# Router tail of the fused attention and expert kernel: last batch's transposes moved to idle score banks, four-deep X1T, table and padding moves

A Trainium2 kernel in raw Bass, reviewed for correctness before it was run.

## The reference

~~~python
import numpy as np
import jax
import jax.numpy as jnp
def _softmax(x, axis=-1):
    return jax.nn.softmax(x, axis=axis)
def _gelu(x):
    return jax.nn.gelu(x, approximate=True)
def _silu(x):
    return jax.nn.silu(x)
def _sigmoid(x):
    return jax.nn.sigmoid(x)
def _layernorm(x, axis=-1, eps=1e-05):
    m = jnp.mean(x, axis=axis, keepdims=True)
    v = jnp.var(x, axis=axis, keepdims=True)
    return (x - m) / jnp.sqrt(v + eps)
def _scatter_add(tgt, idx, src, axis=0):
    return tgt.at[idx].add(src)
def _segment_sum(src, seg, n):
    return jax.ops.segment_sum(src, seg, n)
kernel_name = 'mk_xattn_ffn_d1_seqx_r8_43a415'
def setup_inputs(seed: int=0):
    np.random.seed(seed)
    _w = jnp.asarray
    def _rec_inputs():
        import jax
        import jax.numpy as jnp
        _rk = jax.random.key(seed)
        x = -0.0002928 + 1 * jax.random.normal(jax.random.fold_in(_rk, 1), (128, 64, 128), jnp.float32)
        _lenS = 64 - jax.random.randint(jax.random.fold_in(_rk, 7), (128,), 0, max(1, 64 // 4) + 1, jnp.int32)
        _lenS2 = 64 - jax.random.randint(jax.random.fold_in(_rk, 8), (128,), 0, max(1, 64 // 4) + 1, jnp.int32)
        _ctx_1024P = jax.random.normal(jax.random.fold_in(_rk, 11), (128, 16, 128), jnp.float32)
        _ctx_1024c = jax.random.dirichlet(jax.random.fold_in(_rk, 511), 0.3 * jnp.ones((16,), jnp.float32), (128, 64))
        _ctx_1024t = jnp.einsum('bsk,bkd->bsd', _ctx_1024c, _ctx_1024P)
        _ctx_1024t = _ctx_1024t * jax.lax.rsqrt(jnp.mean(jnp.square(_ctx_1024t)) + 1e-12) * 0.953939
        ctx_1024 = -1.39393e-06 + 0.999914 * (_ctx_1024t + 0.3 * jax.random.normal(jax.random.fold_in(_rk, 611), (128, 64, 128), jnp.float32))
        return (x, ctx_1024)
    x, ctx_1024 = _rec_inputs()
    def _L0_xattn_setup():
        import jax, jax.numpy as jnp
        import numpy as np
        D_MODEL = 128
        NUM_HEADS = 16
        D_K = D_MODEL // NUM_HEADS
        def _split_heads(x, B, S):
            return x.reshape(B, S, NUM_HEADS, D_K).transpose(0, 2, 1, 3)
        key = jax.random.key(seed)
        ks = jax.random.split(key, 12)
        B, S, D = (2, 256, D_MODEL)
        s = 1.0 / np.sqrt(D)
        inp = {'Q': jax.random.normal(ks[0], (B, S, D), jnp.float32), 'K': jax.random.normal(ks[1], (B, S, D), jnp.float32), 'V': jax.random.normal(ks[2], (B, S, D), jnp.float32), 'Wq': jax.random.normal(ks[3], (D, D), jnp.float32) * s, 'bq': jax.random.normal(ks[4], (D,), jnp.float32) * s, 'Wk': jax.random.normal(ks[5], (D, D), jnp.float32) * s, 'bk': jax.random.normal(ks[6], (D,), jnp.float32) * s, 'Wv': jax.random.normal(ks[7], (D, D), jnp.float32) * s, 'bv': jax.random.normal(ks[8], (D,), jnp.float32) * s, 'Wo': jax.random.normal(ks[9], (D, D), jnp.float32) * s, 'bo': jax.random.normal(ks[10], (D,), jnp.float32) * s}
        return inp
    _L0_xattn_all = _L0_xattn_setup()
    _L0_xattn_in = {k: v for k, v in _L0_xattn_all.items() if k in ('Wq', 'bq', 'Wk', 'bk', 'Wv', 'bv', 'Wo', 'bo')}
    del _L0_xattn_all
    def _L0_ffn_setup():
        import jax, jax.numpy as jnp
        import numpy as np
        D_MODEL, D_FF, N_EXP = (128, 512, 8)
        key = jax.random.key(seed)
        ks = jax.random.split(key, 8)
        s = lambda fan_in: 1.0 / np.sqrt(fan_in)
        x = jax.random.normal(ks[0], (4, 256, D_MODEL), dtype=jnp.float32)
        Wr = jax.random.uniform(ks[1], (N_EXP, D_MODEL), jnp.float32, -s(D_MODEL), s(D_MODEL))
        br = jax.random.uniform(ks[2], (N_EXP,), jnp.float32, -s(D_MODEL), s(D_MODEL))
        W1 = jax.random.uniform(ks[3], (N_EXP, D_FF, D_MODEL), jnp.float32, -s(D_MODEL), s(D_MODEL))
        b1 = jax.random.uniform(ks[4], (N_EXP, D_FF), jnp.float32, -s(D_MODEL), s(D_MODEL))
        W2 = jax.random.uniform(ks[5], (N_EXP, D_MODEL, D_FF), jnp.float32, -s(D_FF), s(D_FF))
        b2 = jax.random.uniform(ks[6], (N_EXP, D_MODEL), jnp.float32, -s(D_FF), s(D_FF))
        return {'x': x, 'Wr': Wr, 'br': br, 'W1': W1, 'b1': b1, 'W2': W2, 'b2': b2}
    _L0_ffn_all = _L0_ffn_setup()
    _L0_ffn_in = {k: v for k, v in _L0_ffn_all.items() if k in ('Wr', 'br', 'W1', 'b1', 'W2', 'b2')}
    del _L0_ffn_all
    return {'x': x, 'ctx_1024': ctx_1024, 'L0_xattn_Wq': _L0_xattn_in['Wq'], 'L0_xattn_bq': _L0_xattn_in['bq'], 'L0_xattn_Wk': _L0_xattn_in['Wk'], 'L0_xattn_bk': _L0_xattn_in['bk'], 'L0_xattn_Wv': _L0_xattn_in['Wv'], 'L0_xattn_bv': _L0_xattn_in['bv'], 'L0_xattn_Wo': _L0_xattn_in['Wo'], 'L0_xattn_bo': _L0_xattn_in['bo'], 'L0_ffn_Wr': _L0_ffn_in['Wr'], 'L0_ffn_br': _L0_ffn_in['br'], 'L0_ffn_W1': _L0_ffn_in['W1'], 'L0_ffn_b1': _L0_ffn_in['b1'], 'L0_ffn_W2': _L0_ffn_in['W2'], 'L0_ffn_b2': _L0_ffn_in['b2']}
def reference(x, ctx_1024, L0_xattn_Wq, L0_xattn_bq, L0_xattn_Wk, L0_xattn_bk, L0_xattn_Wv, L0_xattn_bv, L0_xattn_Wo, L0_xattn_bo, L0_ffn_Wr, L0_ffn_br, L0_ffn_W1, L0_ffn_b1, L0_ffn_W2, L0_ffn_b2):
    import jax
    import jax.numpy as jnp
    def _L0_xattn_ref(Q, K, V, Wq, bq, Wk, bk, Wv, bv, Wo, bo):
        import jax, jax.numpy as jnp
        import numpy as np
        D_MODEL = 128
        NUM_HEADS = 16
        D_K = D_MODEL // NUM_HEADS
        def _split_heads(x, B, S):
            return x.reshape(B, S, NUM_HEADS, D_K).transpose(0, 2, 1, 3)
        B, S, D = Q.shape
        q = _split_heads(Q @ Wq.T + bq, B, S)
        k = _split_heads(K @ Wk.T + bk, B, S)
        v = _split_heads(V @ Wv.T + bv, B, S)
        scale = 1.0 / np.sqrt(D_K).astype(np.float32)
        scores = jnp.einsum('bhqd,bhkd->bhqk', q, k) * scale
        probs = jax.nn.softmax(scores, axis=-1)
        out = jnp.einsum('bhqk,bhkd->bhqd', probs, v)
        out = out.transpose(0, 2, 1, 3).reshape(B, S, D)
        return out @ Wo.T + bo
    def _L0_ffn_ref(x, Wr, br, W1, b1, W2, b2):
        import jax, jax.numpy as jnp
        import numpy as np
        D_MODEL, D_FF, N_EXP = (128, 512, 8)
        B, S, D = x.shape
        xf = x.reshape(-1, D)
        logits = xf @ Wr.T + br
        expert_idx = jnp.argmax(logits, axis=-1)
        h = jax.nn.relu(jnp.einsum('td,efd->etf', xf, W1) + b1[:, None, :])
        y = jnp.einsum('etf,edf->etd', h, W2) + b2[:, None, :]
        out = y[expert_idx, jnp.arange(xf.shape[0])]
        return out.reshape(B, S, D)
    x = x + _L0_xattn_ref(_layernorm(x, axis=-1), ctx_1024, ctx_1024, L0_xattn_Wq, L0_xattn_bq, L0_xattn_Wk, L0_xattn_bk, L0_xattn_Wv, L0_xattn_bv, L0_xattn_Wo, L0_xattn_bo)
    x = x + _L0_ffn_ref(_layernorm(x, axis=-1), L0_ffn_Wr, L0_ffn_br, L0_ffn_W1, L0_ffn_b1, L0_ffn_W2, L0_ffn_b2)
    return x
_drawn_inputs = setup_inputs
def setup_inputs(seed=0):
    import zlib
    import numpy as np
    out = dict(_drawn_inputs(seed))
    spreads = {}
    factors = {'L0_xattn_bk': 8.0, 'L0_ffn_b1': 3.258}
    for name, (base, spread) in spreads.items():
        noise = np.random.default_rng([zlib.crc32(name.encode()), seed]).standard_normal(out[name].shape)
        drawn = base * np.exp(spread * noise) if base else spread * noise
        out[name] = jnp.asarray(drawn.astype(out[name].dtype))
    for name, factor in factors.items():
        out[name] = (out[name] * factor).astype(out[name].dtype)
    return out
~~~

## The kernel before

This version passed the check below.

Parts that the change does not touch are left out, as marked.

~~~python
import concourse.bass as bass
from concourse import mybir
from contextlib import ExitStack
import numpy as np
P = 128
D = 128
SEQ = 64
BATCH = 128
TOK = BATCH * SEQ
NT = TOK // P
GT = 4
NG = NT // GT
GW = GT * P
H = 16
DK = D // H
HP = H // 2
E = 8
F = 512
FC = F // P
CAP = TOK + P
NB = TOK // P + E - 1
PADS = NB - TOK // P
ROWS = E * CAP + PADS * P
KR = 4
ST = 8
NS = NT // ST
RR = 8
ID, MU, RS = D, D + 1, D + 2
RW = D + 4
WEW = F + FC + D
EPS = 1e-5
SCALE = float(1.0 / np.sqrt(np.float32(DK)))
# ... lines 33 to 58 left out
M_BN = 4
M_MOM = 11
M_INV = (15, 16)
M_SEED = 12
M_CEN = 13
M_TR = 15
M_LG = 16
M_TOP = 21
M_HOT = 22
M_RANK = 22
M_POS = 23
INV_STEPS = 12
M_XR = 24
M_OUT = M_XR + 3
RK = 2 * P + ST * E
STEPS = NT - ST + M_OUT + ST
class Step:
# ... lines 76 to 81 left out
    def turn(self, k):
        return self.it * (self.ring // k) + self.r // k + 1
    def batch(self, m):
        if self.r != m % ST:
            return None
        j = self.it - m // ST if m >= ST else self.it
        return None if isinstance(j, int) and not 0 <= j < NS else j
def need(eng, sem, value):
    if not isinstance(value, int) or value > 0:
        eng.wait_ge(sem, value)
def steps(eng, first, last, ring, body, peel=0, tail=0):
# ... lines 93 to 96 left out
    if hi - lo > 1:
        with eng.Fori(lo, hi) as it:
            for r in range(ring):
                body(Step(it, r, ring))
    else:
        hi = lo
    for n in range(hi * ring, last):
        body(Step(n // ring, n % ring, ring))
def build(nc, x, ctxT, wts, we, w2, con, pad, ids, out):
    f32, i32 = mybir.dt.float32, mybir.dt.int32
    ALU, ACT, AX = mybir.AluOpType, mybir.ActivationFunctionType, mybir.AxisListType
    x_v = x.rearrange("(t p) d -> p t d", p=P)
    rows = nc.dram_tensor("rows", (ROWS, RW), f32).ap()
    ctx = ExitStack()
    with ctx:
        def sb(name, *shape, dt=f32):
            return ctx.enter_context(nc.sbuf_tensor(name, list(shape), dt))
        def sem(name):
            return ctx.enter_context(nc.semaphore(name))
        def sems(name, n):
            return [sem(f"{name}{i}") for i in range(n)]
        X = sb("X", P, NT, RW)
        BIG = sb("BIG", P, 3 * TOK)
        QT = BIG[:, 0:TOK]
        KT = BIG[:, TOK:2 * TOK]
        V = BIG[:, 2 * TOK:3 * TOK]
        C = sb("C", P, C_END)
        ident, tri, ones = C[:, C_ID:C_ID + P], C[:, C_TRI:C_TRI + P], C[:, C_ONE:C_ONE + P]
        W = sb("W", P, W_END)
        WQ, WK, WV, WO, BV = (W[:, a:a + D] for a in (W_Q, W_K, W_V, W_O, W_BV))
        BO = W[:, W_BO:W_BO + D]
        BQK = W[:, W_BQ:W_BQ + 2]
        WR, BR = W[:, W_R:W_R + E], W[:, W_BR:W_BR + E]
        XC = sb("XC", P, ST, D)
        X1T = sb("X1T", P, 2, 2, P)
        STAT2, MS2 = sb("STAT2", P, ST, 6), sb("MS2", P, 4, ST)
        MINUS, HALF, VAR2, Y, YY = sb("MINUS", P, ST), sb("HALF", P, ST), sb("VAR2", P, ST), sb("Y", P, ST), sb("YY", P, ST)
        LG, PREF = sb("LG", P, ST, E), sb("PREF", P, ST, E)
        TOP = sb("TOP", P, ST)
        HOT = sb("HOT", P, ST + 1, E)
        XR = sb("XR", P, 4, RW)
        BASE = sb("BASE", P, E)
        POS = sb("POS", P, ST + 1, E)
        DEST = sb("DEST", P, ST)
        STAT = sb("STAT", P, GT, 6)
        MS = sb("MS", P, 4, GT)
        MV = sb("MV", P, 2, 2, GT)
        SD = sb("SD", P, 2, GT)
        RSTD = sb("RSTD", P, GT)
        QS = sb("QS", P, KR, P)
        KJ = sb("KJ", P, 2, 2, 4, SEQ)
        KM = sb("KM", P, KR, 2, H, SEQ)
        SB = sb("SB", P, 2, H * SEQ)
        MX = sb("MX", P, 2, H)
        PT = sb("PT", P, 2, HP, P)
        XN = SB[:].rearrange("p r (t d) -> p (r t) d", d=D)[:, 0:2 * GT, :].rearrange("p (r t) d -> p r t d", r=2)
        XNT = SB[:, 1, :].rearrange("p (r w) -> p r w", r=2)
        CT = PT[:].rearrange("p r (k a) d -> p (r k) (a d)", k=2)
        VP = sb("VP", P, 2, 2, HP, 32)
        RD = sb("RD", P, P)
        OT = sb("OT", P, 2, P)
        def big(at, *shape):
            n = int(np.prod(shape))
            v = BIG[:, at:at + n]
            if len(shape) == 2:
                v = v.rearrange("p (a b) -> p a b", a=shape[0])
            if len(shape) == 3:
                v = v.rearrange("p (a b c) -> p a b c", a=shape[0], b=shape[1])
            return v, at + n
        at = 0
        PADR, at = big(at, RW)
        CMP, at = big(at, NB * E)
        TE, at = big(at, 6, E)
        TB, at = big(at, 4, NB)
        WE, at = big(at, E, WEW)
        RT, at = big(at, RR, RW)
        RN, at = big(at, 4, P)
        XT, at = big(at, 2, P)
        km = KM[:].rearrange("p r b h k -> p (r b h k)")
        W2 = km[:, 0:E * F].rearrange("p (e c d) -> p e c d", e=E, c=FC)
        WS = km[:, E * F:E * F + 4 * WEW].rearrange("p (r f) -> p r f", r=4)
        HT = SB[:, 0, :].rearrange("p (r f) -> p r f", r=2)
        YO = SB[:, 1, :].rearrange("p (r d) -> p r d", r=RR)
        assert at <= 3 * TOK
        IDS = sb("IDS", P, NT, dt=i32)
        DESTI = sb("DESTI", P, ST, dt=i32)
        TABI = sb("TABI", 1, 2, NB, dt=i32)
        CNTI = sb("CNTI", 1, E, dt=i32)
        PS = ctx.enter_context(nc.psum_tensor("PS", [P, 8 * 512], f32))
        def bank(k, n=1):
            return PS[:, 512 * k:512 * (k + n)]
        con_in, w_in, ids_in, w2_in = sem("con_in"), sem("w_in"), sem("ids_in"), sem("w2_in")
        x_in, ct_in = sems("x_in", 4), sems("ct_in", 4)
        stat_done, mv_done, sd_done, rstd_done, xn_done = (sem(n) for n in ("stat_done", "mv_done", "sd_done", "rstd_done", "xn_done"))
        xt_done, xnt_ready = sem("xt_done"), sem("xnt_ready")
        q_done, k_done, v_done = sem("q_done"), sem("k_done"), sem("v_done")
        q_kept, k_kept, v_kept = sem("q_kept"), sem("k_kept"), sem("v_kept")
        bo_mm, bo_ready, xb_done = sem("bo_mm"), sem("bo_ready"), sem("xb_done")
        zeroed = sem("zeroed")
        qs_in, km_in = sems("qs_in", KR), sems("km_in", KR)
        kj_done, vp_done = sem("kj_done"), sem("vp_done")
        s_done, mx_done, sub_done, exp_done = (sem(n) for n in ("s_done", "mx_done", "sub_done", "exp_done"))
        pt_done, pt_ready, od_done, rd_done, ot_ready = (sem(n) for n in ("pt_done", "pt_ready", "od_done", "rd_done", "ot_ready"))
        wo_done, x1_done = sem("wo_done"), sem("x1_done")
        half_done, gap_done, half2, gap2 = (sem(n) for n in ("half_done", "gap_done", "half2", "gap2"))
        stat2, mv2, inv_step, xc_done, scaled = (sem(n) for n in ("stat2", "mv2", "inv_step", "xc_done", "scaled"))
        seed_step = sem("seed_step")
        id_done, xt2_done, x1t_ready = (sem(n) for n in ("id_done", "xt2_done", "x1t_ready"))
        lgp_done, lg_ready, top_done, eq_done, pref_done, best_done, hot_done = (
            sem(n) for n in ("lgp_done", "lg_ready", "top_done", "eq_done", "pref_done", "best_done", "hot_done"))
        rank_done, zero_row, pos_done, posm_done, dest_done, desti_done = (
            sem(n) for n in ("rank_done", "zero_row", "pos_done", "posm_done", "dest_done", "desti_done"))
        base_carry = sem("base_carry")
        routed, sent, xr_ready = sems("routed", 4), sem("sent"), sem("xr_ready")
        padr_in, pads_out, pad_out = sem("padr_in"), sem("pads_out"), sem("pad_out")
        cnt_ready, tab_step, tab_ready = sem("cnt_ready"), sem("tab_step"), sem("tab_ready")
        rt_in, ws_ready, y_out = sems("rt_in", RR), sem("ws_ready"), sems("y_out", RR)
        we_in, rn_done = sem("we_in"), sem("rn_done")
        bx_done, bxt_ready, h_done, hb_done, h_ready = (sem(n) for n in ("bx_done", "bxt_ready", "h_done", "hb_done", "h_ready"))
        y_done, yx_done, yo_ready = sem("y_done"), sem("yx_done"), sem("yo_ready")
        block = ctx.enter_context(nc.Block())
        @block.sync
        def _(sp):
            def load_group(s):
                def go(before):
                    if before:
                        sp.wait_ge(stat_done, s.n - 3)
                    sp.dma_start(X[:, bass.ds(s.n * GT, GT), 0:D], x_v[:, bass.ds(s.n * GT, GT), :]).then_inc(x_in[s.r], 16)
                    if isinstance(s.n, int) and s.n == 0:
                        sp.dma_start(C[:], con).then_inc(con_in, 16)
                        sp.dma_start(W[:], wts).then_inc(w_in, 16)
                        sp.dma_start(IDS[:], ids).then_inc(ids_in, 16)
                    if before:
                        sp.wait_ge(v_done, s.n - 3)
                        sp.wait_ge(k_done, s.n - 3)
                    sp.dma_start(CT[:, s.r, :], ctxT[:, bass.ds(s.n * GW, GW)]).then_inc(ct_in[s.r], 16)
                go(not isinstance(s.n, int) or s.n >= 4)
            steps(sp, 0, NG, 4, load_group, peel=4)
            sp.wait_ge(zeroed, 2)
            sp.wait_ge(q_kept, 1)
            def spread(s):
                need(sp, s_done, s.n - KR + 1)
                sp.dma_start(QS[:, s.r, :], QT[:, bass.ds(s.n * P, P)]).then_inc(qs_in[s.r], 16)
                sp.wait_ge(kj_done, s.n + 1)
                for g in range(4):
                    r = slice(32 * g, 32 * g + 32)
                    sp.dma_start(KM[r, s.r, :, 4 * g:4 * g + 4, :], KJ[r, s.r % 2]).then_inc(km_in[s.r], 16)
            for n in range(KR):
                spread(Step(0, n, KR))
            sp.wait_ge(q_kept, NG)
            steps(sp, KR, NT, KR, spread, peel=4)
            sp.wait_ge(s_done, NT)
            sp.dma_start(W2, w2).then_inc(w2_in, 16)
            sp.wait_ge(vp_done, NT)
            for r in range(KR):
                sp.wait_ge(qs_in[r], 16 * (NT // KR))
            sp.dma_start(PADR[:], pad).then_inc(padr_in, 16)
            sp.dma_start(WE[:], we).then_inc(we_in, 16)
            sp.wait_ge(padr_in, 16)
            for k in range(PADS):
                sp.dma_start(rows[E * CAP + k * P:E * CAP + (k + 1) * P, :], PADR[:]).then_inc(pads_out, 16)
            sp.wait_ge(cnt_ready, 1)
            for e in range(E // 2):
                end = sp.value_load(CNTI[0:1, e:e + 1], min_val=0, max_val=ROWS - P)
                sp.dma_start(rows[bass.ds(end, P), :], PADR[:]).then_inc(pads_out, 16)
            sp.wait_ge(tab_ready, 1)
            sp.wait_ge(pads_out, 16 * (PADS + E))
            for q in range(4):
                sp.wait_ge(routed[q], 16 * NT // 4)
            def load_block(s):
                whole = not isinstance(s.n, int)
                if whole or s.n < NB:
                    row = sp.value_load(TABI[0:1, 0, bass.ds(s.n, 1)], min_val=0, max_val=ROWS - P)
                    need(sp, y_out[s.r], 16 * s.it)
                    sp.dma_start(RT[:, s.r, :], rows[bass.ds(row, P), :]).then_inc(rt_in[s.r], 16)
            steps(sp, 0, NB, RR, load_block, peel=RR)
        @block.gpsimd
        def _(pool):
            nc.gpsimd.memset(KM[:], 0.0).then_inc(zeroed, 1)
            nc.gpsimd.memset(VP[:], 0.0).then_inc(zeroed, 1)
            pool.wait_ge(ids_in, 16)
            nc.gpsimd.tensor_copy(X[:, :, ID:ID + 1].bitcast(i32), IDS[:].unsqueeze(2)).then_inc(id_done, 1)
            nc.gpsimd.memset(X[:, :, RS + 1:RW], 0.0).then_inc(id_done, 1)
            pool.wait_ge(bo_ready, 1)
            def add_bias(s):
                pool.wait_ge(xn_done, s.n + 1)
                g = X[:, bass.ds(s.n * GT, GT), 0:D]
                nc.gpsimd.tensor_tensor(g, g, BO.unsqueeze(1).to_broadcast([P, GT, D]), ALU.add).then_inc(xb_done, 1)
            jmask = C[:, C_JM:C_JM + 4 * SEQ].rearrange("p (j k) -> p j k", j=4)
            def copies(s):
                whole = not isinstance(s.n, int)
                b2 = s.back(2)
                if whole or b2.n >= 0:
                    pool.wait_ge(km_in[b2.r % KR], 64 * b2.turn(KR))
                for b in range(2):
                    k = KT[:, bass.ds(s.n * P + SEQ * b, SEQ)].unsqueeze(1).to_broadcast([P, 4, SEQ])
                    last = nc.gpsimd.tensor_tensor(KJ[:, s.r % 2, b], k, jmask, ALU.mult)
                last.then_inc(kj_done, 1)
# ... lines 295 to 302 left out
            pool.wait_ge(id_done, 2)
            last_row, last_token = pool.to_reg(ROWS - 1), pool.to_reg(TOK - 1)
            def newton(j, first, last):
                ops = []
                for turn in range(INV_STEPS // 4):
                    end = Y[:] if turn < INV_STEPS // 4 - 1 else X[:, bass.ds(j * ST, ST), RS]
                    ops += [lambda: nc.gpsimd.tensor_tensor(YY[:], Y[:], Y[:], ALU.mult),
                            lambda: nc.gpsimd.tensor_tensor(YY[:], YY[:], HALF[:], ALU.mult),
                            lambda: nc.gpsimd.tensor_tensor(YY[:], C[:, C_1H:C_1H + ST], YY[:], ALU.subtract),
                            lambda dst=end: nc.gpsimd.tensor_tensor(dst, YY[:], Y[:], ALU.mult)]
                for k in range(first, last):
                    ops[k]().then_inc(inv_step, 1)
                    pool.wait_ge(inv_step, INV_STEPS * j + k + 1)
            def masks(s):
                whole = not isinstance(s.n, int)
                if whole or KR <= s.n < NT:
                    copies(s)
# ... lines 320 to 344 left out
                for t in range(ST):
                    j = s.batch(M_OUT + t)
                    if j is not None:
                        pool.wait_ge(xr_ready, j * ST + t + 1)
                        pool.sem_inc(sent, 1)
                        nc.gpsimd.indirect_dma_start(
                            out=rows, out_offset=bass.IndirectOffsetOnAxis(ap=DESTI[:, t:t + 1], axis=0),
                            in_=XR[:, t % 4, :], in_offset=None,
                            bounds_check=last_row, oob_is_err=False).then_inc(routed[t % 4], 16)
            steps(pool, 0, STEPS, ST, masks, peel=32, tail=STEPS - NT)
            def home(s):
                pool.wait_ge(yo_ready, s.n + 1)
                pool.sem_inc(sent, 1)
                nc.gpsimd.indirect_dma_start(
                    out=out, out_offset=bass.IndirectOffsetOnAxis(ap=RT[:, s.r, ID:ID + 1].bitcast(i32), axis=0),
                    in_=YO[:, s.r, :], in_offset=None, bounds_check=last_token, oob_is_err=False).then_inc(y_out[s.r], 16)
            steps(pool, 0, NB, RR, home)
            for r in range(RR):
                pool.wait_ge(y_out[r], 16 * len(range(r, NB, RR)))
        @block.scalar
        def _(act):
# ... lines 366 to 371 left out
            def keep(t):
                whole = not isinstance(t.n, int)
                if whole or t.n < NG:
                    root(t.n, SD[:, t.r, :], MV[:, t.r, 1, :], 2, mv_done, sd_done, rstd_done)
                if not whole and t.n < 1:
                    return
                s = t.back(1)
                act.wait_ge(xt_done, s.n + 1)
                need(act, q_done, s.n - 1)
                nc.scalar.copy(XNT[:, s.r, :], bank(s.r)).then_inc(xnt_ready, 1)
                act.wait_ge(k_done, s.n + 1)
                nc.scalar.activation(KT[:, bass.ds(s.n * GW, GW)], bank(4 + s.r), ACT.Identity, bias=BQK[:, 1:2]).then_inc(k_kept, 1)
                act.wait_ge(q_done, s.n + 1)
                nc.scalar.activation(QT[:, bass.ds(s.n * GW, GW)], bank(2 + s.r), ACT.Identity, bias=BQK[:, 0:1]).then_inc(q_kept, 1)
            steps(act, 0, NG + 1, 2, keep, peel=4, tail=1)
            def softmax(s):
                whole = not isinstance(s.n, int)
                for i in range(4):
                    j = s.batch(M_CEN + i)
                    if j is not None:
                        act.wait_ge(mv2, j + 1)
                        need(act, xt2_done, 4 * j - 3 + i)
                        for t in (2 * i, 2 * i + 1):
                            last = nc.scalar.activation(XC[:, t, :], X[:, bass.ds(j * ST + t, 1), 0:D].rearrange("p a d -> p (a d)"),
                                                        ACT.Identity, bias=MINUS[:, t:t + 1])
                        last.then_inc(xc_done, 1)
                for i in range(4):
                    j = s.batch(M_TR + 1 + i)
                    if j is not None:
                        act.wait_ge(xt2_done, 4 * j + i + 1)
                        need(act, lgp_done, 4 * j + i - 1)
                        nc.scalar.copy(X1T[:, i % 2].rearrange("p t d -> p (t d)"), bank(7)[:, 0:2 * P]).then_inc(x1t_ready, 1)
                for t in range(ST):
                    j = s.batch(M_XR + t)
                    if j is not None:
                        turn = 2 * j + t // 4
                        need(act, routed[t % 4], 16 * turn)
                        act.wait_ge(inv_step, INV_STEPS * (j + 1))
                        nc.scalar.copy(XR[:, t % 4, :], X[:, bass.ds(j * ST + t, 1), :].rearrange("p a w -> p (a w)")).then_inc(xr_ready, 1)
                if whole or s.n < NT:
                    act.wait_ge(sub_done, s.n + 1)
                    nc.scalar.activation(SB[:, s.r % 2, :], SB[:, s.r % 2, :], ACT.Exp, scale=SCALE).then_inc(exp_done, 1)
                if whole or 1 <= s.n < NT + 1:
                    b = s.back(1)
                    act.wait_ge(pt_done, b.n + 1)
                    need(act, od_done, b.n - 1)
                    nc.scalar.copy(PT[:, b.r % 2].rearrange("p a b -> p (a b)"), bank(4, 2)).then_inc(pt_ready, 1)
            steps(act, 0, STEPS, ST, softmax, peel=32, tail=STEPS - NT)
            act.wait_ge(padr_in, 16)
            act.wait_ge(cnt_ready, 1)
            for e in range(E // 2, E):
                end = act.value_load(CNTI[0:1, e:e + 1], min_val=0, max_val=ROWS - P)
                act.dma_start(rows[bass.ds(end, P), :], PADR[:]).then_inc(pads_out, 16)
            act.wait_ge(we_in, 16)
            act.wait_ge(tab_ready, 1)
            def ffn(s):
                whole = not isinstance(s.n, int)
                if whole or 1 <= s.n < NB + 1:
                    b = s.back(1)
                    act.wait_ge(bx_done, b.n + 1)
                    need(act, h_done, b.n - 1)
                    nc.scalar.copy(XT[:, b.r % 2, :], bank(b.r % 2)[:, 0:P]).then_inc(bxt_ready, 1)
                if whole or s.n < NB:
                    need(act, h_done, s.n - 3)
                    need(act, yx_done, s.n - 3)
                    ex = act.value_load(TABI[0:1, 1, bass.ds(s.n, 1)], min_val=0, max_val=E - 1)
                    nc.scalar.copy(WS[:, s.r % 4, :], WE[:, bass.ds(ex, 1), :].rearrange("p e f -> p (e f)")).then_inc(ws_ready, 1)
                if whole or s.n >= 2:
                    b = s.back(2)
                    act.wait_ge(hb_done, b.n + 1)
                    nc.scalar.activation(HT[:, b.r % 2, :], HT[:, b.r % 2, :], ACT.Relu).then_inc(h_ready, 1)
            steps(act, 0, NB + 2, RR, ffn, peel=RR, tail=2)
        @block.vector
        def _(dve):
            def moments(n, st, ms, mean, minus, var, half, gap, mv, var_read):
# ... lines 447 to 453 left out
                nc.vector.tensor_scalar(mean, ms[:, 0, :], 0.5, None, ALU.mult)
                if minus is not None:
                    nc.vector.tensor_scalar(minus, ms[:, 0, :], -0.5, None, ALU.mult)
                nc.vector.scalar_tensor_tensor(ms[:, 3, :], ms[:, 2, :], 0.25, ms[:, 2, :], ALU.mult, ALU.mult).then_inc(gap, 1)
# ... lines 458 to 464 left out
            def normalise(dst, src, mean, inv):
                return nc.vector.tensor_scalar(dst, src, mean, inv, ALU.subtract, ALU.mult)
            def stage1(s):
                whole = not isinstance(s.n, int)
                if whole or s.n < NG:
                    dve.wait_ge(x_in[s.r], 16 * (s.it + 1))
                    xg = X[:, bass.ds(s.n * GT, GT), 0:D]
# ... lines 472 to 493 left out
                dve.wait_ge(v_done, b.n + 1)
                nc.vector.tensor_copy(V[:, bass.ds(b.n * GW, GW)], bank(6 + b.r % 2)).then_inc(v_kept, 1)
            steps(dve, 0, NG + 2, 4, stage1, peel=4, tail=2)
            nc.vector.memset(HOT[:, ST, :], 0.0).then_inc(zero_row, 1)
            nc.vector.tensor_copy(BASE[:], C[:, C_BASE:C_BASE + E]).then_inc(base_carry, 1)
            def stage3_early(s):
                j = s.batch(M_TOP)
                if j is not None:
                    need(dve, dest_done, j)
                    need(dve, hot_done, j)
                    dve.wait_ge(lgp_done, 4 * j + 4)
                    dve.wait_ge(inv_step, INV_STEPS * (j + 1))
                    nc.vector.tensor_tensor(PREF[:], bank(7)[:, 2 * P:2 * P + ST * E].rearrange("p (t e) -> p t e", e=E),
                                            X[:, bass.ds(j * ST, ST), RS:RS + 1].to_broadcast([P, ST, E]), ALU.mult).then_inc(scaled, 1)
                    dve.wait_ge(scaled, j + 1)
                    nc.vector.tensor_tensor(LG[:], PREF[:], BR.unsqueeze(1).to_broadcast([P, ST, E]), ALU.add).then_inc(lg_ready, 1)
# ... lines 510 to 524 left out
                if j is not None:
# ... lines 526 to 529 left out
                    nc.vector.tensor_tensor(POS[:], bank(7)[:, RK:RK + (ST + 1) * E].rearrange("p (t e) -> p t e", e=E),
                                            BASE[:].unsqueeze(1).to_broadcast([P, ST + 1, E]), ALU.add).then_inc(pos_done, 1)
                    dve.wait_ge(pos_done, j + 1)
                    nc.vector.tensor_copy(BASE[:], POS[:, ST, :]).then_inc(base_carry, 1)
                    nc.vector.tensor_tensor(LG[:], POS[:, 0:ST, :], HOT[:, 0:ST, :], ALU.mult).then_inc(posm_done, 1)
# ... lines 535 to 537 left out
            def stage2(s):
# ... lines 539 to 545 left out
                if whole or s.n < NT:
# ... lines 547 to 552 left out
                    nc.vector.tensor_tensor(SB[:, s.r % 2].rearrange("p (h k) -> p h k", h=H), sc,
                                            MX[:, s.r % 2, :].unsqueeze(2).to_broadcast([P, H, SEQ]), ALU.subtract).then_inc(sub_done, 1)
                if whole or 2 <= s.n < NT + 2:
                    b = s.back(2)
# ... lines 557 to 592 left out
            dve.wait_ge(vp_done, NT)
            dve.wait_ge(base_carry, NS + 1)
            nc.vector.tensor_copy(CNTI[:], BASE[0:1, :]).then_inc(cnt_ready, 1)
            made = [0]
            def link(ins):
# ... lines 598 to 622 left out
            link(nc.vector.tensor_scalar(TB[0:1, 2, :], TB[0:1, 0, :], float(E - 1), None, ALU.min))
            nc.vector.tensor_copy(TABI[:, 1, :], TB[0:1, 2, :]).then_inc(tab_ready, 1)
            def ffn(s):
                whole = not isinstance(s.n, int)
# ... lines 627 to 631 left out
                if whole or 2 <= s.n < NB + 2:
# ... lines 633 to 635 left out
                    nc.vector.tensor_tensor(HT[:, b.r % 2, :].rearrange("p (c t) -> p c t", c=FC),
                                            bank(2 + b.r % 2).rearrange("p (c t) -> p c t", c=FC),
                                            WS[:, b.r % 4, F:F + FC].unsqueeze(2).to_broadcast([P, FC, P]),
                                            ALU.add).then_inc(hb_done, 1)
                if whole or s.n >= 3:
                    b = s.back(3)
                    need(dve, y_out[b.r], 16 * b.it)
# ... lines 643 to 646 left out
                    nc.vector.tensor_tensor(YO[:, b.r, :], YO[:, b.r, :], RT[:, b.r, 0:D], ALU.add).then_inc(yo_ready, 1)
            steps(dve, 0, NB + 3, RR, ffn, peel=RR, tail=3)
        @block.tensor
        def _(pe):
            pe.wait_ge(con_in, 16)
            pe.wait_ge(w_in, 16)
            nc.tensor.matmul(bank(7)[:, 0:D], BV, WO, start=True, stop=True).then_inc(bo_mm, 1)
            def stage1(s):
                whole = not isinstance(s.n, int)
                pe.wait_ge(xn_done, s.n + 1)
                need(pe, xnt_ready, s.n - 1)
                for t in range(GT):
                    last = nc.tensor.transpose(bank(s.r % 2)[:, t * P:(t + 1) * P], XN[:, s.r % 2, t, :], ident)
                last.then_inc(xt_done, 1)
                pe.wait_ge(ct_in[s.r], 16 * (s.it + 1))
                need(pe, k_kept, s.n - 1)
                nc.tensor.matmul(bank(4 + s.r % 2), WK, CT[:, s.r, :], start=True, stop=True).then_inc(k_done, 1)
                need(pe, v_kept, s.n - 1)
                if isinstance(s.n, int) and s.n == 1:
                    pe.wait_ge(bo_ready, 1)
                for b in range(2 * GT):
                    for r in range(2):
                        h = slice(SEQ * r, SEQ * r + SEQ)
                        last = nc.tensor.matmul(bank(6 + s.r % 2)[h, b * SEQ:(b + 1) * SEQ], CT[:, s.r, b * SEQ:(b + 1) * SEQ],
                                                WV[:, h], start=True, stop=True)
                last.then_inc(v_done, 1)
                pe.wait_ge(xnt_ready, s.n + 1)
                need(pe, q_kept, s.n - 1)
                nc.tensor.matmul(bank(2 + s.r % 2), WQ, XNT[:, s.r % 2, :], start=True, stop=True).then_inc(q_done, 1)
            steps(pe, 0, NG, 4, stage1, peel=4)
            pe.wait_ge(q_kept, NG)
            pe.wait_ge(v_kept, NG)
            ob = C[:, C_OB:C_OB + 64].rearrange("p (s m) -> p s m", s=2)
            def project(b):
                pe.wait_ge(ot_ready, b.n + 1)
                nc.tensor.matmul(bank(6)[:, 0:128], OT[:, b.r % 2, :], WO, start=True, stop=True).then_inc(wo_done, 1)
            def stage2(s):
                whole = not isinstance(s.n, int)
                if whole or s.n < NT:
                    pe.wait_ge(qs_in[s.r % KR], 16 * s.turn(KR))
                    pe.wait_ge(km_in[s.r % KR], 64 * s.turn(KR))
                    need(pe, sub_done, s.n - 1)
                    for half in range(2):
                        for b in range(2):
                            if half and b and (whole or s.n >= 3):
                                project(s.back(3))
                            q = QS[:, s.r % KR, SEQ * b:SEQ * b + SEQ]
                            k = KM[:, s.r % KR, b, 8 * half:8 * half + 8, :]
                            last = nc.tensor.matmul(bank(2 * (s.r % 2) + half)[SEQ * b:SEQ * b + SEQ, :], q, k, start=True, stop=True)
                    last.then_inc(s_done, 1)
                elif s.n < NT + 3:
                    project(s.back(3))
                if whole or 1 <= s.n < NT + 1:
                    b1 = s.back(1)
                    pe.wait_ge(exp_done, b1.n + 1)
                    need(pe, pt_ready, b1.n)
                    for hp in range(HP):
                        last = nc.tensor.transpose(bank(4, 2)[:, hp * P:(hp + 1) * P], SB[:, b1.r % 2, hp * P:(hp + 1) * P], ident)
                    last.then_inc(pt_done, 1)
                if whole or 2 <= s.n < NT + 2:
                    b2 = s.back(2)
                    pe.wait_ge(pt_ready, b2.n + 1)
                    pe.wait_ge(vp_done, b2.n + 1)
                    need(pe, x1_done, b2.n)
                    for b in range(2):
                        for z in range(2):
                            for c in range(4):
                                nc.tensor.matmul(bank(6)[32 * c:32 * c + 32, SEQ * b:SEQ * b + SEQ],
                                                 VP[:, b2.r % 2, b, 2 * c + z, :], PT[:, b2.r % 2, 2 * c + z, SEQ * b:SEQ * b + SEQ],
                                                 start=z == 0, stop=z == 1)
                    for z in range(2):
                        for c in range(4):
                            last = nc.tensor.matmul(bank(6)[32 * c:32 * c + 32, P:2 * P], ob[:, z, :],
                                                    PT[:, b2.r % 2, 2 * c + z, :], start=z == 0, stop=z == 1)
                    last.then_inc(od_done, 1)
                for i in range(4):
                    j = s.batch(M_LG + i)
                    if j is not None:
                        pe.wait_ge(x1t_ready, 4 * j + i + 1)
                        for t in range(2):
                            at = 2 * P + (2 * i + t) * E
                            last = nc.tensor.matmul(bank(7)[:, at:at + E], X1T[:, i % 2, t, :], WR, start=True, stop=True)
                        last.then_inc(lgp_done, 1)
                for i in range(4):
                    j = s.batch(M_TR + i)
                    if j is not None:
                        pe.wait_ge(xc_done, 4 * j + i + 1)
                        need(pe, x1t_ready, 4 * j + i)
                        if i == 0:
                            need(pe, pos_done, j)
                        for t in range(2):
                            last = nc.tensor.transpose(bank(7)[:, t * P:(t + 1) * P], XC[:, 2 * i + t, :], ident)
                        last.then_inc(xt2_done, 1)
                j = s.batch(M_RANK)
                if j is not None:
                    pe.wait_ge(hot_done, j + 1)
                    sums = bank(7)[:, RK:RK + (ST + 1) * E]
                    nc.tensor.matmul(sums, tri, HOT[:].rearrange("p t e -> p (t e)"), start=True, stop=False)
                    for t in range(ST):
                        last = nc.tensor.matmul(sums[:, (t + 1) * E:].rearrange("p (t e) -> p t e", e=E), ones,
                                                HOT[:, t:t + 1, :].to_broadcast([P, ST - t, E]), start=False, stop=t == ST - 1)
                    last.then_inc(rank_done, 1)
            pe.wait_ge(zero_row, 1)
            steps(pe, 0, STEPS, ST, stage2, peel=24, tail=STEPS - NT)
            pe.wait_ge(sub_done, NT)
            pe.wait_ge(pt_ready, NT)
            pe.wait_ge(w2_in, 16)
            pe.wait_ge(tab_ready, 1)
            def transpose_rows(s):
                whole = not isinstance(s.n, int)
                pe.wait_ge(rn_done, s.n + 1)
                need(pe, bxt_ready, s.n - 1)
                nc.tensor.transpose(bank(s.r % 2)[:, 0:P], RN[:, s.r % 4, :], ident).then_inc(bx_done, 1)
            def ffn(s):
                whole = not isinstance(s.n, int)
                if whole or s.n >= 2:
                    ex = pe.value_load(TABI[0:1, 1, bass.ds(s.back(2).n, 1)], min_val=0, max_val=E - 1)
                if whole or s.n < NB:
                    transpose_rows(s)
                if whole or 1 <= s.n < NB + 1:
                    b = s.back(1)
                    pe.wait_ge(bxt_ready, b.n + 1)
                    pe.wait_ge(ws_ready, b.n + 1)
                    need(pe, hb_done, b.n - 1)
                    for c in range(FC):
                        last = nc.tensor.matmul(bank(2 + b.r % 2)[:, c * P:(c + 1) * P], WS[:, b.r % 4, c * P:(c + 1) * P],
                                                XT[:, b.r % 2, :], start=True, stop=True)
                    last.then_inc(h_done, 1)
                if whole or s.n >= 2:
                    b = s.back(2)
                    pe.wait_ge(h_ready, b.n + 1)
                    need(pe, yx_done, b.n - 1)
                    for c in range(FC):
                        w = W2[:, bass.ds(ex, 1), c, :].rearrange("p a d -> p (a d)")
                        last = nc.tensor.matmul(bank(4 + b.r % 2)[:, 0:D], HT[:, b.r % 2, c * P:(c + 1) * P], w,
                                                start=c == 0, stop=c == FC - 1)
                    last.then_inc(y_done, 1)
            steps(pe, 0, NB + 2, RR, ffn, peel=RR, tail=2)
def kernel(x, ctx_1024, L0_xattn_Wq, L0_xattn_bq, L0_xattn_Wk, L0_xattn_bk, L0_xattn_Wv, L0_xattn_bv,
           L0_xattn_Wo, L0_xattn_bo, L0_ffn_Wr, L0_ffn_br, L0_ffn_W1, L0_ffn_b1, L0_ffn_W2, L0_ffn_b2):
# ... lines 787 to 807 left out
    args = [nc.dram_tensor("in_" + k, a.shape, mybir.dt.from_np(a.dtype), kind="ExternalInput").ap()
            for k, a in arrays.items()]
    out = nc.dram_tensor("out", (TOK, D), mybir.dt.float32, kind="ExternalOutput").ap()
# ... lines 811 to 814 left out
~~~

## The change

The change shortens the drain between the attention pipeline and the expert phase. For the last batch of eight tiles, the four feature-major transposes are issued together into PSUM banks 0 to 3, which are idle once the last scores have been consumed, and X1T grows to four slots so that the copies need not alternate. TABI moves into the dead QT part of BIG to pay for the larger X1T. All expert padding stores go to the sync queue, and the wait for the routed rows moves to just before the first block load.

~~~diff
--- before.py
+++ after.py
@@ -127,9 +127,9 @@
         BO = W[:, W_BO:W_BO + D]
         BQK = W[:, W_BQ:W_BQ + 2]
         WR, BR = W[:, W_R:W_R + E], W[:, W_BR:W_BR + E]
         XC = sb("XC", P, ST, D)
-        X1T = sb("X1T", P, 2, 2, P)
+        X1T = sb("X1T", P, 4, 2, P)
         STAT2, MS2 = sb("STAT2", P, ST, 6), sb("MS2", P, 4, ST)
         MINUS, HALF, VAR2, Y, YY = sb("MINUS", P, ST), sb("HALF", P, ST), sb("VAR2", P, ST), sb("Y", P, ST), sb("YY", P, ST)
         LG, PREF = sb("LG", P, ST, E), sb("PREF", P, ST, E)
         TOP = sb("TOP", P, ST)
@@ -167,8 +167,10 @@
         PADR, at = big(at, RW)
         CMP, at = big(at, NB * E)
         TE, at = big(at, 6, E)
         TB, at = big(at, 4, NB)
+        TABI, at = big(at, 2, NB)
+        TABI = TABI[0:1].bitcast(i32)
         WE, at = big(at, E, WEW)
         RT, at = big(at, RR, RW)
         RN, at = big(at, 4, P)
         XT, at = big(at, 2, P)
@@ -179,9 +181,8 @@
         YO = SB[:, 1, :].rearrange("p (r d) -> p r d", r=RR)
         assert at <= 3 * TOK
         IDS = sb("IDS", P, NT, dt=i32)
         DESTI = sb("DESTI", P, ST, dt=i32)
-        TABI = sb("TABI", 1, 2, NB, dt=i32)
         CNTI = sb("CNTI", 1, E, dt=i32)
         PS = ctx.enter_context(nc.psum_tensor("PS", [P, 8 * 512], f32))
         def bank(k, n=1):
             return PS[:, 512 * k:512 * (k + n)]
@@ -213,8 +214,10 @@
         rt_in, ws_ready, y_out = sems("rt_in", RR), sem("ws_ready"), sems("y_out", RR)
         we_in, rn_done = sem("we_in"), sem("rn_done")
         bx_done, bxt_ready, h_done, hb_done, h_ready = (sem(n) for n in ("bx_done", "bxt_ready", "h_done", "hb_done", "h_ready"))
         y_done, yx_done, yo_ready = sem("y_done"), sem("yx_done"), sem("yo_ready")
+        def tr_bank(j, i):
+            return i if isinstance(j, int) and j == NS - 1 else 7
         block = ctx.enter_context(nc.Block())
         @block.sync
         def _(sp):
             def load_group(s):
@@ -255,19 +258,20 @@
             sp.wait_ge(padr_in, 16)
             for k in range(PADS):
                 sp.dma_start(rows[E * CAP + k * P:E * CAP + (k + 1) * P, :], PADR[:]).then_inc(pads_out, 16)
             sp.wait_ge(cnt_ready, 1)
-            for e in range(E // 2):
+            for e in range(E):
                 end = sp.value_load(CNTI[0:1, e:e + 1], min_val=0, max_val=ROWS - P)
                 sp.dma_start(rows[bass.ds(end, P), :], PADR[:]).then_inc(pads_out, 16)
             sp.wait_ge(tab_ready, 1)
             sp.wait_ge(pads_out, 16 * (PADS + E))
-            for q in range(4):
-                sp.wait_ge(routed[q], 16 * NT // 4)
             def load_block(s):
                 whole = not isinstance(s.n, int)
                 if whole or s.n < NB:
                     row = sp.value_load(TABI[0:1, 0, bass.ds(s.n, 1)], min_val=0, max_val=ROWS - P)
+                    if isinstance(s.n, int) and s.n == 0:
+                        for q in range(4):
+                            sp.wait_ge(routed[q], 16 * NT // 4)
                     need(sp, y_out[s.r], 16 * s.it)
                     sp.dma_start(RT[:, s.r, :], rows[bass.ds(row, P), :]).then_inc(rt_in[s.r], 16)
             steps(sp, 0, NB, RR, load_block, peel=RR)
         @block.gpsimd
@@ -398,10 +402,10 @@
                 for i in range(4):
                     j = s.batch(M_TR + 1 + i)
                     if j is not None:
                         act.wait_ge(xt2_done, 4 * j + i + 1)
-                        need(act, lgp_done, 4 * j + i - 1)
-                        nc.scalar.copy(X1T[:, i % 2].rearrange("p t d -> p (t d)"), bank(7)[:, 0:2 * P]).then_inc(x1t_ready, 1)
+                        need(act, lgp_done, 4 * j - 3 + i)
+                        nc.scalar.copy(X1T[:, i].rearrange("p t d -> p (t d)"), bank(tr_bank(j, i))[:, 0:2 * P]).then_inc(x1t_ready, 1)
                 for t in range(ST):
                     j = s.batch(M_XR + t)
                     if j is not None:
                         turn = 2 * j + t // 4
@@ -416,13 +420,8 @@
                     act.wait_ge(pt_done, b.n + 1)
                     need(act, od_done, b.n - 1)
                     nc.scalar.copy(PT[:, b.r % 2].rearrange("p a b -> p (a b)"), bank(4, 2)).then_inc(pt_ready, 1)
             steps(act, 0, STEPS, ST, softmax, peel=32, tail=STEPS - NT)
-            act.wait_ge(padr_in, 16)
-            act.wait_ge(cnt_ready, 1)
-            for e in range(E // 2, E):
-                end = act.value_load(CNTI[0:1, e:e + 1], min_val=0, max_val=ROWS - P)
-                act.dma_start(rows[bass.ds(end, P), :], PADR[:]).then_inc(pads_out, 16)
             act.wait_ge(we_in, 16)
             act.wait_ge(tab_ready, 1)
             def ffn(s):
                 whole = not isinstance(s.n, int)
@@ -676,8 +675,13 @@
             steps(pe, 0, NG, 4, stage1, peel=4)
             pe.wait_ge(q_kept, NG)
             pe.wait_ge(v_kept, NG)
             ob = C[:, C_OB:C_OB + 64].rearrange("p (s m) -> p s m", s=2)
+            def feature_major(j, i):
+                pe.wait_ge(xc_done, 4 * j + i + 1)
+                for t in range(2):
+                    last = nc.tensor.transpose(bank(tr_bank(j, i))[:, t * P:(t + 1) * P], XC[:, 2 * i + t, :], ident)
+                last.then_inc(xt2_done, 1)
             def project(b):
                 pe.wait_ge(ot_ready, b.n + 1)
                 nc.tensor.matmul(bank(6)[:, 0:128], OT[:, b.r % 2, :], WO, start=True, stop=True).then_inc(wo_done, 1)
             def stage2(s):
@@ -724,20 +728,23 @@
                     if j is not None:
                         pe.wait_ge(x1t_ready, 4 * j + i + 1)
                         for t in range(2):
                             at = 2 * P + (2 * i + t) * E
-                            last = nc.tensor.matmul(bank(7)[:, at:at + E], X1T[:, i % 2, t, :], WR, start=True, stop=True)
+                            last = nc.tensor.matmul(bank(7)[:, at:at + E], X1T[:, i, t, :], WR, start=True, stop=True)
                         last.then_inc(lgp_done, 1)
                 for i in range(4):
                     j = s.batch(M_TR + i)
-                    if j is not None:
-                        pe.wait_ge(xc_done, 4 * j + i + 1)
-                        need(pe, x1t_ready, 4 * j + i)
-                        if i == 0:
-                            need(pe, pos_done, j)
-                        for t in range(2):
-                            last = nc.tensor.transpose(bank(7)[:, t * P:(t + 1) * P], XC[:, 2 * i + t, :], ident)
-                        last.then_inc(xt2_done, 1)
+                    if j is None or (isinstance(j, int) and j == NS - 1):
+                        continue
+                    need(pe, x1t_ready, 4 * j + i)
+                    if i == 0:
+                        need(pe, pos_done, j)
+                    feature_major(j, i)
+                j = s.batch(M_TR)
+                if isinstance(j, int) and j == NS - 1:
+                    pe.wait_ge(sub_done, NT)
+                    for i in range(4):
+                        feature_major(j, i)
                 j = s.batch(M_RANK)
                 if j is not None:
                     pe.wait_ge(hot_done, j + 1)
                     sums = bank(7)[:, RK:RK + (ST + 1) * E]
~~~

## The check

The check is the build for the chip, then a run in the instruction-level simulator with its race detector on. The run must end, and the outputs must be finite and agree with the reference within bounds. The ways it can end:

A. it passes
B. a data race: two accesses to the same memory (SBUF, PSUM or DRAM) that nothing orders, a PSUM bank conflict among them
C. a semaphore race: a wait that different increments can meet, or an increment or clear that is not ordered with a wait and can change what the wait sees
D. deadlock or hang: instructions wait on each other for ever, whether the build finds the cycle, the simulator stops, or the run times out
E. NaN or inf turns up in an output or on the way
F. wrong values: finite, but they differ from the reference by more than the check allows
G. a read of memory that was never written or still holds another tile's data, or an access out of bounds
H. the build refuses the kernel: no space, an operand or instruction that the hardware rules do not allow, or a check of the builder such as low-precision accumulation
I. the chip stops the program with an error

## The review, before the run

**Which steps take the new path.** `STEPS` is 91, and `tail=STEPS - NT` leaves steps from 64 on unrolled. Batch 7 has `M_TR` at step 71, so `j == NS - 1` is a Python integer there. PE's loop trips 3 to 7 give `j` at most 6 at `M_TR`, so `tr_bank` returns 7 for them correctly.

**Banks 0–3.** The last scores are written at step 63 and read by DVE. `pe.wait_ge(sub_done, NT)` orders those reads before the new transposes. ACT copies bank `i` only after `xt2_done` 29+i. The expert phase reuses these banks after `tab_ready`. That follows the last POS, rank, HOT, PREF, `lgp_done` 32 and `x1t_ready` 32, so all four copies are finished. Safe.

**X1T.** Slot `i` is reused one batch later. `need(act, lgp_done, 4*j - 3 + i)` is exactly the count after the previous batch's matmul `i`. Safe.

**Deadlock.** PE at step 71 now waits for `xc_done` 32, which ACT posts first thing in step 72. ACT gets there needing `xt2_done` 28 (PE step 66), `mv2` 8 and `routed[3]` 176 (a send at Pool step 70). None of the visible waits needs PE step 71. No cycle is visible.

**TABI in BIG.** The offset is 132+568+48+284 = 1032 and the end is 1174, inside QT. The whole overlay ends at 8150, below 8192, so nothing spills into KT. The QT loads finish before PE's `qs_in` waits, then `s_done`, then DVE's later table writes. The bitcast keeps the element size, and partition 0 is the only one used. Safe.

**Pads and routed rows.** SP now issues 7+8 = 15 stores, matching `16 * (PADS + E)`. The wait for `routed` sits in peeled step 0, before any block load, at 256 per semaphore. Safe.

**SBUF space.** The visible tensors come to about 208,856 bytes per partition without C. Against 208 KiB that leaves about 4.1 KB for C, whose width is hidden. X1T adds 2048 bytes and TABI returns 568. This is tight, but the TABI move suggests the total was counted.

**Bank 7, the least trusted place.** Bank 7 holds three regions: transposes in columns 0–255, logits in 256–319 and ranks in 320–391. In the old code every batch began with `need(pe, pos_done, j)`. That held PE off bank 7 until DVE had read the previous batch's ranks, and it covered the logit matmuls too, because they follow the transposes.

The new code skips that wait for batch 7, since its transposes leave bank 7. Its logit matmuls still write `bank(7)[:, at:at + E]`.

- Batch 6: rank matmuls run at PE step 70. DVE's `POS` add reads `bank(7)[:, RK:RK + (ST + 1) * E]` at step 71.
- Batch 7: logits run at PE steps 72 to 75, each after `x1t_ready` 29 to 32.
- `x1t_ready` 29 comes from ACT step 72, which waits for `xt2_done` 29 and `lgp_done` 25. `xt2_done` 29 comes from PE step 71, which waits for `sub_done` 64 (DVE step 63) and `xc_done`.
- `xc_done` rests on `mv2` 8, which by `M_MOM` belongs to DVE step 67. ACT's `routed` waits up to its step-75 copy reach only batch 5's sends.

No link in that chain follows the batch 6 `POS` read. `hot_done` 8 would, but PE waits for it only at step 78. A DVE read and four pairs of PE writes on bank 7, all partitions, are therefore unordered.

The columns are disjoint, so the values would survive a byte-level view. The Trainium skill's PSUM page, however, says that two engines on one bank and quadrant collide whichever columns they touch. In time, `POS` probably finishes first: PE has eight transposes to issue and ACT a copy to make. A detector that looks only at overlap in time could miss it. One that asks for an ordering by bank will report it. The removed wait protected disjoint columns of this same bank, which suggests that bank ordering matters to this check.

**Numerics.** The arithmetic is unchanged. The logits' `start=True` clears bank bits only after the batch 6 rank group has closed.

Chances: A 35, B 52, C 1, D 3, E 1, F 1, G 1, H 5, I 1.

Forecast: B

## The result

The version failed with a data race.

~~~text
PsumBankConflict: PSUM bank conflict (core 0): PE WRITE(PS) and the earlier DVE READ(PS) both use PSUM bank 7, partitions 0-31, and nothing orders them: the earlier instruction is DVE instruction #805 and engine PE is only synchronized with DVE instructions through #804. Two engines may not access one 2048-byte PSUM bank within the same 32-partition quadrant at the same time, reads included and whether or not their bytes overlap (here partitions 0-127 on DVE and 0-127 on PE): the bank is one single-ported RAM per partition and the hardware does not arbitrate. On trn2 the NEFF runs to completion and NRT reports TRAINIUM_NC_ERROR_TYPE_PSUM_COLLISION (NRT_EXEC_COMPLETED_WITH_ERR, code 1004), a colliding read can return corrupted data and a colliding Activation or DVE write is mostly dropped; measured for every pairing of a PE write, an Activation read or write and a DVE read or write in one block, clean across quadrants and across banks. Order the two with a semaphore wait, or put them on different banks. (neuron-cc's scheduler fences such pairs, in a pass concourse does not run; Tile serializes the accesses to each PSUM bank.)
Prior Instruction I-4433 : DVE TensorTensor wait:S[posm_done]>=6 out=[dt.float32@POS_set:[[72, 128], [1, 72]]] in=[dt.float32@PS_set+3904:[[4096, 128], [1, 72]], dt.float32@BASE_set:[[8, 128], [0, 9], [1, 8]]] op=AluOpType.add  update:S[pos_done]++1
Current Instruction I-6721 :  PE Matmult wait:S[x1t_ready]>=29 out=[dt.float32@PS_set+3840:[[4096, 128], [1, 8]]] in=[dt.float32@W_set+770:[[786, 128], [1, 8]], dt.float32@X1T_set:[[1024, 128], [1, 128]]] start_tensor_calc=True stop_tensor_calc=True tile_size=(128, 128) tile_position=(0, 0) 
~~~

## The repair

A later version passed the same check. Against the failing version:

~~~diff
--- before.py
+++ after.py
@@ -721,18 +721,20 @@
                     for z in range(2):
                         for c in range(4):
                             last = nc.tensor.matmul(bank(6)[32 * c:32 * c + 32, P:2 * P], ob[:, z, :],
                                                     PT[:, b2.r % 2, 2 * c + z, :], start=z == 0, stop=z == 1)
                     last.then_inc(od_done, 1)
                 for i in range(4):
                     j = s.batch(M_LG + i)
                     if j is not None:
                         pe.wait_ge(x1t_ready, 4 * j + i + 1)
+                        if i == 0:
+                            need(pe, pos_done, j)
                         for t in range(2):
                             at = 2 * P + (2 * i + t) * E
                             last = nc.tensor.matmul(bank(7)[:, at:at + E], X1T[:, i, t, :], WR, start=True, stop=True)
                         last.then_inc(lgp_done, 1)
                 for i in range(4):
                     j = s.batch(M_TR + i)
                     if j is None or (isinstance(j, int) and j == NS - 1):
                         continue
                     need(pe, x1t_ready, 4 * j + i)
~~~

## Why

**The fault.** The change gives the last batch its own transpose path. In `stage2` on PE, `if j is None or (isinstance(j, int) and j == NS - 1): continue` skips the lines after it for batch 7. One of those lines is `need(pe, pos_done, j)`. The replacement block waits for `sub_done` and, inside `feature_major`, for `xc_done`. Neither wait concerns bank 7.

The skipped wait had two jobs. It kept the transposes off bank 7 until DVE had read the previous batch's ranks. By PE program order it did the same for the logit matmuls one step later. The transposes left bank 7, but the logits did not: they still go to `bank(7)[:, at:at + E]`.

**The message, worked out.**

- Bank 7 starts at 7·512 = 3584.
- The DVE operand `PS_set+3904` is 3584 + 320, which is `RK`. So the instruction is the `POS` add.
- It waits for `posm_done>=6`, and `posm_done` is raised once per batch after that batch's `POS`. The read therefore belongs to batch 6 or later. Batch 7's read depends on batch 7's logits, so this is batch 6, at step 6·8 + 23 = 71.
- The PE operand `PS_set+3840` is 3584 + 256, so `at` is `2 * P` with `i` and `t` both 0.
- Its wait `x1t_ready>=29` is 4·7 + 0 + 1. This is the first logit matmul of batch 7, at step 56 + 16 = 72.

PE is known to follow DVE only through #804, and the `POS` read is #805. This fits PE's wait for `hot_done` 7 before the batch 6 rank matmuls, with the `POS` read as DVE's next instruction. The lines that raise `hot_done` are left out, so naming #804 is an inference.

Of the waits shown that PE makes between those rank matmuls and this logit matmul, none follows the `POS` read. The columns are 256–263 against 320–391, disjoint, but the rule is per bank and quadrant.

**The repair.** Under `if i == 0:` it adds `need(pe, pos_done, j)` before the logit matmuls.

- For batch 7 the value is 7. The batch 6 `POS` add raises it, with `.then_inc(pos_done, 1)` on the reading instruction itself.
- The read has therefore completed before the write starts, which is a real ordering and not only silence for the checker.
- The pairs `i` = 1 to 3 follow in PE order and need no wait of their own.
- For batches 1 to 6 the wait repeats what the transposes of the same batch already waited for. For batch 0, `need` drops it in unrolled code.
- It adds no cycle: the `POS` read needs the batch 6 ranks, which PE issued at step 70, before the waiting matmul.

The rest of the change stands untouched in the version that passed: the four-slot `X1T`, `TABI` inside `BIG`, the padding stores on sync, the later `routed` waits, and banks 0 to 3 for the transposes. None of it had to change to remove this fault, though the move to banks 0 to 3 is what took the wait away.

**Not settled.** The message reports a missing order. It does not show how far apart in time the read and the write fall.

## On a chip

It would do harm if the read and the write meet: the Trainium skill's PSUM page says that a PE write and a DVE read on one bank and quadrant raise PSUM_COLLISION (status 1004) and can corrupt the read even at disjoint columns, and here the read feeds the expert positions. Whether the two would meet on a chip is not run; PE has eight transposes and ACT a copy before that write, so the read may usually finish first, but nothing in the code guarantees it.

## The review in hindsight

The forecast was right, and on the exact pair that the tool names: the batch 6 `POS` read against batch 7's logit matmuls in bank 7.

The deciding step was to ask what the skipped `need(pe, pos_done, j)` had covered beyond the transposes it stood in front of: "it covered the logit matmuls too, because they follow the transposes". The review then followed the remaining waits back (`x1t_ready` 29, `xt2_done` 29, `sub_done`, `xc_done`, `mv2` 8) and found none that comes after the read. It also observed that the removed wait had guarded disjoint columns of one bank, which argued for a check by bank.

It kept 35 for a pass, and had said that a detector that looks only at overlap in time could miss the pair. The message answers that: it reports the pair because "nothing orders them", and compares by bank and quadrant.

## What to carry to other kernels

When an instruction moves to another PSUM bank and its wait goes with it, list every later instruction on the same engine that relied on that wait through program order, and check which of them still use the old bank. Here the transposes left bank 7 and the logit matmuls stayed. Compare PSUM accesses by bank and 32-partition quadrant, since disjoint columns do not separate two engines. A special case for the last trip needs the full list of waits of the ordinary path, each kept or closed by name.
